# A change to a kernel

A Trainium2 kernel in raw Bass. Each change is traced through the code before it is run; then its result is given, and at the end why.

## The inputs

The reference program's inputs, by name, type and shape:

~~~text
x: float32 [1024, 512]
src: int32 [33792]
dst: int32 [33792]
edge_attr_128: float32 [33792, 128]
L0_gnn_weight: float32 [512, 512]
L0_gnn_bias: float32 [512]
L1_gnn_W1: float32 [512, 640]
L1_gnn_b1: float32 [512]
L1_gnn_W2: float32 [512, 512]
L1_gnn_b2: float32 [512]
L1_gnn_W_ih: float32 [1536, 512]
L1_gnn_W_hh: float32 [1536, 512]
L1_gnn_b_ih: float32 [1536]
L1_gnn_b_hh: float32 [1536]
L1_gnn_gamma: float32 [512]
L1_gnn_beta: float32 [512]
L1_gnn_run_mean: float32 [512]
L1_gnn_run_var: float32 [512]
L2_gnn_W: float32 [512, 1536]
L3_gnn_wc: float32 [512, 512]
L3_gnn_wn: float32 [512, 512]
L3_gnn_bias: float32 [512]
~~~

## The kernel

This version passes the check below. Parts that the changes do not touch are left out, as marked.

~~~python
from contextlib import ExitStack
import concourse.bass as bass
from concourse import mybir
# ... lines 4 to 9 stand in the diff
U16 = mybir.dt.uint16
AX_X = mybir.AxisListType.X
P = 128
KB = 256
EPS = 1e-5
FAR = 1.0e6
BIG = 1.0e30
TINY = 1.0e-30
def gnn_kernel(nc, x, x_t, src_t, dst_t, attr_t, w0, b0, w1h_t, w1e_t, b1, w2_t, b2, wih_t, whh_t,
               bih, bhh, gamma, beta, run_mean, run_var, wqkv, wc, wn, b3, out):
    N, D = x.shape
    EA, E = attr_t.shape
    NB = N // P
    KD = D // P
    SUPER = 2
    TILES = E // P
    SUPERS = TILES // SUPER
    RING = 4
    NV = -(-(SUPERS + NB - 1) // RING) * RING
    TURNS = NV // RING
    NT = NV * SUPER
    H = 8
    DH = D // H
    assert EA == P and TILES * P == E and TILES % SUPER == 0 and SUPER == 2 and N == 2 * 512 and D == 512
    p_dram = nc.dram_tensor("messages_dram", [N, D], F32, kind="Internal").ap()
    with ExitStack() as ctx:
        def sb(name, shape, dt):
# ... lines 37 to 43 stand in the diff
            return at(kb, n * width / KB).rearrange("p (a b) -> p a b", a=n)
        ct = rows(0, NB, N)
        xn = rows(32, NB, D)
        b0_s, b1_s = at(48, 2), at(50, 2)
        brz_s, bhh_rz = at(52, 4), at(56, 4)
        bin_s, bhn_s = at(60, 2), at(62, 2)
        bn_a, bn_b = at(64, 2), at(66, 2)
        mean_s, var_s = at(68, 2), at(70, 2)
        y_s = rows(72, 2, D)
# ... lines 53 to 74 stand in the diff
        agg_t = rows(120, KD, N)
        m_t = rows(92, KD, N)
        indeg_row = at(162, 4)[0:1, :]
        rz_s = rows(120, 2, 2 * D)
        n_s = rows(128, 2, D)
        d_s = rows(132, 2, D)
        x2t = rows(76, KD, N)
        q_t = rows(92, KD, N)
        k_t = rows(108, KD, N)
        v_s = rows(124, NB, D)
        wk_s, wv_s, wc_s = rows(140, KD, D), rows(148, KD, D), rows(156, KD, D)
# ... lines 86 to 90 left out
        prob_t = rows(180, 2, N)
        att = rows(76, NB, D)
        x3t = rows(92, KD, N)
        bet = rows(108, NB, D)
        ident = sb("ident", [P, P], F32)
        ones = sb("ones", [P, P], F32)
        node_h = sb("node_h", [P, N], F16)
        node_f = sb("node_f", [P, P], F32)
        visit_f = sb("visit_f", [P, NV], F32)
        dst_v = sb("dst_v", [P, NV, SUPER], F32)
        src_v = sb("src_v", [P, NV, SUPER], F32)
# ... lines 102 to 108 stand in the diff
        first_i = sb("first_i", [P, NB], I32)
        first_f = sb("first_f", [P, NB], F32)
        hits = sb("hits", [P, 1], F32)
        covered = sb("covered", [P, 1], F32)
        open_f = sb("open_f", [P, 1], F32)
        open_p = sb("open_p", [P, 1], F32)
        rounds_f = sb("rounds_f", [P, 1], F32)
        rounds_i = sb("rounds_i", [P, 1], I32)
        idx = sb("idx", [P, RING, SUPER], I32)
        eps_s = sb("eps_s", [P, 1], F32)
        dinv = sb("dinv", [P, NB], F32)
        indeg = sb("indeg", [P, NB], F32)
# ... lines 121 to 131 left out
        ps = ctx.enter_context(nc.psum_tensor("ps", [P, 8, 512], F32))
        phase = sem("phase")
        s_edges, s_x, s_xt, s_w0, s_bias, s_w1h, s_w1e, s_w2 = (sem(f"loaded_{n}") for n in
            ("edges", "x", "xt", "w0", "bias", "w1h", "w1e", "w2"))
        s_whh, s_wih, s_wq, s_wkv, s_wcn = (sem(f"loaded_{n}") for n in ("whh", "wih", "wq", "wkv", "wcn"))
        s_attr = [sem(f"attr_loaded_{u}") for u in range(RING)]
        s_gath = [sem(f"gathered_{u}") for u in range(RING)]
        s_pw = [sem(f"messages_stored_{u}") for u in range(4)]
        s_out = [sem(f"out_stored_{u}") for u in range(2)]
        const_set = sem("const_set")
        dve_step = sem("dve_step")
        act_step = sem("act_step")
        pool_step = sem("pool_step")
        idx_set = sem("idx_set")
        xb_set = sem("xb_set")
# ... lines 147 to 160 stand in the diff
        s_mm, s_low, s_exp, s_prob, s_tr, s_tout, s_pv, s_att = (sem(n) for n in
            ("score_mm", "low_set", "exp_set", "prob_set", "prob_tr", "prob_t_set", "pv_mm", "att_set"))
        bet_mm, bet_out, l3_mm, l3_y, x3b_set = (sem(n) for n in ("bet_mm", "bet_out", "l3_mm", "l3_y", "x3b_set"))
        def end_phase(eng, n):
            eng.drain().then_inc(phase, 1)
            eng.wait_ge(phase, 4 * n)
        def rounds(eng, body):
            eng.wait_ge(plan_set, 1)
            n = eng.value_load(rounds_i[0:1, 0:1], min_val=1, max_val=NB)
            with eng.Fori(0, NB) as r:
                with eng.If(r < n):
# ... lines 172 to 174 left out
        def _(sp):
            sp.dma_start(edge_i[:, 0, :], dst_t).then_inc(s_edges, 16)
            sp.dma_start(edge_i[:, 1, :], src_t).then_inc(s_edges, 16)
            sp.dma_start(w0_s, w0.rearrange("(k p) n -> p k n", p=P)).then_inc(s_w0, 16)
            sp.dma_start(xt, x_t.rearrange("(k p) n -> p k n", p=P)).then_inc(s_xt, 16)
            sp.dma_start(xn, x.rearrange("(b p) n -> p b n", p=P)).then_inc(s_x, 16)
            for dest, vec in ((b0_s, b0), (b1_s, b1), (brz_s, bih[0:2 * D]), (bhh_rz, bhh[0:2 * D]),
                              (bin_s, bih[2 * D:3 * D]), (bhn_s, bhh[2 * D:3 * D]), (bn_a, gamma),
                              (bn_b, beta), (mean_s, run_mean), (var_s, run_var), (b3_s[:], b3)):
# ... lines 184 to 199 stand in the diff
                        v = turn * RING + u
                        first = sp.value_load(tile_i[0:1, bass.ds(v, 1)], min_val=0, max_val=SUPERS - 1)
                        sp.wait_ge(attr_mm, r * NT + v * SUPER + 2)
# ... lines 203 to 209 stand in the diff
            sp.wait_ge(gate_mm, NB)
            sp.dma_start(wk_s, wqkv[:, D:2 * D].rearrange("(k p) n -> p k n", p=P)).then_inc(s_wkv, 16)
            sp.dma_start(wv_s, wqkv[:, 2 * D:3 * D].rearrange("(k p) n -> p k n", p=P)).then_inc(s_wkv, 16)
            sp.dma_start(wc_s, wc.rearrange("(k p) n -> p k n", p=P)).then_inc(s_wcn, 16)
            sp.dma_start(wn_s, wn.rearrange("(k p) n -> p k n", p=P)).then_inc(s_wcn, 16)
            for i in range(NB):
                sp.wait_ge(x_set, 3 * NB + i + 1)
                sp.dma_start(out[i * P:(i + 1) * P, :], xn[:, i, :]).then_inc(s_out[i % 2], 16)
            for u in range(2):
                sp.wait_ge(s_out[u], 16 * (NB // 2))
        @block.gpsimd
        def _(pool):
            pool.memset(ident[:], 0.0).then_inc(pool_step, 1)
# ... lines 223 to 228 stand in the diff
            pool.tensor_copy(node_f[:], iota_i[:, 0:P]).then_inc(const_set, 1)
            pool.tensor_copy(visit_f[:], iota_i[:, 0:NV]).then_inc(const_set, 1)
            pool.tensor_copy(node_h[:], iota_i).then_inc(const_set, 1)
            pool.wait_ge(s_x, 16)
            pool.wait_ge(s_bias, 12 * 16)
# ... lines 234 to 239 stand in the diff
                pool.wait_ge(s_pw[u], 32)
            def gather_round(r):
                with pool.Fori(0, TURNS) as turn:
# ... lines 243 to 253 stand in the diff
                                in_offset=bass.IndirectOffsetOnAxis(ap=idx[:, u, j:j + 1], axis=0),
                            ).then_inc(s_gath[u], 16)
            rounds(pool, gather_round)
            end_phase(pool, 3)
            end_phase(pool, 4)
            end_phase(pool, 5)
            end_phase(pool, 6)
        @block.scalar
        def _(act):
            def layer_std(n):
                act.wait_ge(var_set, n + 1)
                act.activation(std[:, n:n + 1], mv[:, n, 1:2], ACT.Sqrt, bias=eps_s[:, 0:1]).then_inc(std_set, 1)
            def turned(n, dest, bank):
                act.wait_ge(t_mm, n + 1)
                i = n % NB
                act.activation(dest[:, :, i * P:(i + 1) * P],
                               ps[:, bank, :].rearrange("p (k n) -> p k n", k=KD), ACT.Copy).then_inc(t_out, 1)
# ... lines 271 to 294 stand in the diff
                        for j in range(SUPER):
# ... lines 296 to 302 stand in the diff
                turned(NB + b, agg_t, b % 2)
            act.activation(var_s, var_s, ACT.Sqrt, bias=eps_s[:, 0:1]).then_inc(bn_std, 1)
            for c in range(2):
                act.wait_ge(row_mm, c + 1)
                act.activation(indeg_row[0:1, c * 512:(c + 1) * 512], ps[0:1, 2 + c, :], ACT.Copy).then_inc(row_out, 1)
            for g in range(2 * KD):
                act.wait_ge(mt_mm, g + 1)
                act.activation(m_t[:, g % KD, (g // KD) * 512:(g // KD + 1) * 512], ps[:, 4 + g % 4, :], ACT.Copy)\
# ... lines 311 to 322 left out
            for i in range(NB):
                act.wait_ge(cn_mm, i + 1)
                act.activation(cnt_n[:, i, :], ps[:, 2 + 2 * (i % 2):4 + 2 * (i % 2), :].rearrange("p a n -> p (a n)"),
                               ACT.Copy, accum_out=outdeg[:, i:i + 1]).then_inc(cn_out, 1)
            for g in range(4 * KD + NB):
                act.wait_ge(qkv_mm, g + 1)
                bank = ps[:, 6 + g % 2, :]
                if g < 2 * KD:
                    act.activation(q_t[:, g % KD, (g // KD) * 512:(g // KD + 1) * 512], bank, ACT.Copy,
                                   scale=-float(DH) ** -0.5).then_inc(qkv_out, 1)
# ... lines 333 to 336 left out
                else:
                    act.activation(v_s[:, g - 4 * KD, :], bank, ACT.Copy).then_inc(qkv_out, 1)
# ... lines 339 to 356 left out
            for i in range(NB + 2):
# ... lines 358 to 361 left out
                if i >= 2:
                    act.wait_ge(bet_mm, i - 1)
                    act.activation(bet[:, i - 2, :], ps[:, 2 + i % 2, :], ACT.Copy).then_inc(bet_out, 1)
            for i in range(NB):
                layer_std(3 * NB + i)
        @block.tensor
        def _(pe):
            def turn_block(n, source, bank, free=None):
# ... lines 370 to 376 stand in the diff
            pe.wait_ge(s_xt, 16)
            for i in range(NB):
                if i >= 4:
                    pe.wait_ge(sup_out, i - 3)
                for k in range(KD):
                    mm = pe.matmul(ps[:, i % 4, :], xt[:, k, i * P:(i + 1) * P], w0_s[:, k, :],
                                   start=(k == 0), stop=(k == KD - 1))
# ... lines 384 to 409 stand in the diff
            for i in range(NB + 4):
                if i < NB:
                    if i >= 4:
# ... lines 413 to 421 stand in the diff
                    pe.wait_ge(x_set, n + 1)
                    if n >= 2:
                        pe.wait_ge(t_out, n - 1)
                    turn_block(n, xn, 4 + n % 2)
                if i >= 4:
                    n = i - 4
                    pe.wait_ge(t_out, n + 1)
                    if n >= 2:
                        pe.wait_ge(p_out, n - 1)
                    for k in range(KD):
                        mm = pe.matmul(ps[:, 6 + n % 2, :], xt[:, k, n * P:(n + 1) * P], w1h_s[:, k, :],
                                       start=(k == 0), stop=(k == KD - 1))
# ... lines 434 to 441 stand in the diff
                    slot = n // SUPER % RING
                    if n % SUPER == 0:
                        pe.wait_ge(s_attr[slot], (r * TURNS + turn + n // (RING * SUPER)) * 16 + 16)
                    pe.wait_ge(pre_set, t + 5)
                    pe.matmul(ps[:, n % 4, :], attr_s[:, slot, (n % SUPER) * P:(n % SUPER + 1) * P], w1e_s,
                              start=True, stop=True).then_inc(attr_mm, 1)
                def body(turn, last):
                    for n in range(RING * SUPER):
# ... lines 450 to 463 stand in the diff
                    body(turn, False)
                body(TURNS - 1, True)
            rounds(pe, edge_round)
            end_phase(pe, 3)
            for b in range(NB):
                if b >= 2:
                    pe.wait_ge(t_out, NB + b - 1)
                turn_block(NB + b, agg, b % 2)
            for b in range(NB):
                mm = pe.transpose(ps[0:1, 2 + b // 4, (b % 4) * P:(b % 4 + 1) * P], indeg[:, b:b + 1], ident[:])
                if b % 4 == 3:
                    mm.then_inc(row_mm, 1)
            pe.wait_ge(s_w2, 16)
# ... lines 477 to 488 left out
            pe.wait_ge(s_whh, 16)
            pe.wait_ge(s_wih, 32)
            pe.wait_ge(mt_out, 2 * KD)
            for i in range(NB):
# ... lines 493 to 502 left out
                for k in range(KD):
                    wih = wih_a if k < 2 else wih_b
                    for c in range(3):
                        mm = pe.matmul(ps[:, q + c, :], m_t[:, k, s], wih[:, k % 2, c * D:(c + 1) * D],
                                       start=(k == 0 and c == 2), stop=(k == KD - 1))
                mm.then_inc(gate_mm, 1)
# ... lines 509 to 513 left out
            for i in range(NB):
                if i >= 2:
                    pe.wait_ge(cn_out, i - 1)
                for b in range(NB):
                    mm = pe.transpose(ps[:, 2 + 2 * (i % 2) + b // 4, (b % 4) * P:(b % 4 + 1) * P],
                                      ct[:, b, i * P:(i + 1) * P], ident[:])
                mm.then_inc(cn_mm, 1)
            pe.wait_ge(t_out, 3 * NB)
            pe.wait_ge(s_wq, 16)
            for g in range(4 * KD + NB):
# ... lines 524 to 527 left out
                for k in range(KD):
                    if g < 4 * KD:
                        w = wq_s if g < 2 * KD else wk_s
                        n = g % (2 * KD)
                        mm = pe.matmul(ps[:, 6 + g % 2, :], w[:, k, (n % KD) * P:(n % KD + 1) * P],
                                       x2t[:, k, (n // KD) * 512:(n // KD + 1) * 512], start=(k == 0), stop=(k == KD - 1))
                    else:
                        i = g - 4 * KD
                        mm = pe.matmul(ps[:, 6 + g % 2, :], x2t[:, k, i * P:(i + 1) * P], wv_s[:, k, :],
                                       start=(k == 0), stop=(k == KD - 1))
                mm.then_inc(qkv_mm, 1)
            end_phase(pe, 5)
            def scores(u):
# ... lines 541 to 544 left out
                for c in range(2):
                    mm = pe.matmul(ps[:, 2 * (u % 2) + c, :], q_t[o:o + DH, h // 2, i * P:(i + 1) * P],
                                   k_t[o:o + DH, h // 2, c * 512:(c + 1) * 512], start=True, stop=True)
                mm.then_inc(s_mm, 1)
            def turn_probs(u):
# ... lines 550 to 552 left out
                for b in range(NB):
                    mm = pe.transpose(ps[:, 4 + b // 4, (b % 4) * P:(b % 4 + 1) * P],
                                      prob[:, u % 2, b * P:(b + 1) * P], ident[:])
                mm.then_inc(s_tr, 1)
            def weigh(u):
# ... lines 558 to 561 left out
                for b in range(NB):
                    mm = pe.matmul(ps[:, 6 + h % 2, i * DH:(i + 1) * DH], prob_t[:, u % 2, b * P:(b + 1) * P],
                                   v_s[:, b, h * DH:(h + 1) * DH], start=(b == 0), stop=(b == NB - 1))
                mm.then_inc(s_pv, 1)
# ... lines 566 to 575 left out
            for i in range(NB + 1):
# ... lines 577 to 581 left out
                if i:
# ... lines 583 to 586 left out
                    for k in range(KD):
                        mm = pe.matmul(ps[:, 2 + n % 2, :], x3t[:, k, n * P:(n + 1) * P], wn_s[:, k, :],
                                       start=(k == 0), stop=(k == KD - 1))
                    mm.then_inc(bet_mm, 1)
            for i in range(NB):
# ... lines 592 to 596 left out
                for b in range(NB):
                    if i == 0:
                        pe.wait_ge(bet_out, b + 1)
                    mm = pe.matmul(ps[:, 5 + 2 * (i % 2), :], ct[:, b, i * P:(i + 1) * P], bet[:, b, :],
                                   start=(b == 0), stop=(b == NB - 1))
                mm.then_inc(l3_mm, 1)
        @block.vector
        def _(dve):
            done = [0]
            def link(ins):
                done[0] += 1
                ins.then_inc(dve_step, 1)
                dve.wait_ge(dve_step, done[0])
# ... lines 610 to 612 left out
            def norm_apply(n):
                dve.wait_ge(std_set, n + 1)
                link(dve.reciprocal(rstd[:, n:n + 1], std[:, n:n + 1]))
                dve.tensor_scalar(xn[:, n % NB, :], y_s[:, n % 2, :], mv[:, n, 0:1], rstd[:, n:n + 1],
                                  ALU.subtract, ALU.mult).then_inc(x_set, 1)
            flat = lambda t: t[:, :, :].rearrange("p v j -> p (v j)")
            dve.memset(flat(dst_f)[:, TILES:NT], FAR)
            dve.memset(flat(src_f)[:, TILES:NT], 0.0)
# ... lines 621 to 623 left out
            for b in range(1, NB):
                dve.tensor_scalar(flat(rel), flat(dst_f), float(b * P), 0.0, ALU.is_lt, ALU.add,
                                  accum_out=below[:, b - 1:b]).then_inc(below_set, 1)
                dve.wait_ge(below_set, b)
            dve.wait_ge(below_sum, 1)
            link(dve.tensor_copy(first_i[:, 0:NB - 1], ps[:, 6, 0:NB - 1]))
# ... lines 630 to 636 stand in the diff
            link(dve.tensor_scalar(blk[:], visit_f[:], first_f[:, 0:1], None, ALU.is_ge))
            for b in range(2, NB):
                link(dve.scalar_tensor_tensor(blk[:], visit_f[:], first_f[:, b - 1:b], blk[:], ALU.is_ge, ALU.add))
            link(dve.memset(dst_v[:], 0.0))
            link(dve.memset(src_v[:], 0.0))
            for b in range(NB):
                link(dve.tensor_scalar(is_k, blk[:], float(b), None, ALU.is_equal))
                mask = is_k[:, b:NV].unsqueeze(2).broadcast_to([P, NV - b, SUPER])
                for a_f, a_v in ((dst_f, dst_v), (src_f, src_v)):
                    link(dve.tensor_tensor(plan_t[:, b:NV, :], a_f[:, 0:NV - b, :], mask, ALU.mult))
                    link(dve.tensor_tensor(a_v[:, b:NV, :], a_v[:, b:NV, :], plan_t[:, b:NV, :], ALU.add))
            blk_b = blk[:].unsqueeze(2).broadcast_to([P, NV, SUPER])
            link(dve.scalar_tensor_tensor(rel[:], blk_b, -float(P), dst_v[:], ALU.mult, ALU.add))
            link(dve.tensor_scalar(flat(plan_t), flat(rel), 0.0, None, ALU.is_ge))
            dve.scalar_tensor_tensor(flat(plan_t), flat(rel), float(P), flat(plan_t), ALU.is_lt, ALU.mult,
                                     accum_out=hits[:]).then_inc(hits_set, 1)
            dve.wait_ge(hits_sum, 1)
            link(dve.tensor_scalar(covered[:], ps[:, 7, 0:1], float(E), None, ALU.is_equal))
            link(dve.tensor_scalar(open_f[:], covered[:], -1.0, 1.0, ALU.mult, ALU.add))
            link(dve.tensor_scalar(open_p[:], open_f[:], -float(P), None, ALU.mult))
            link(dve.tensor_scalar(rounds_f[:], open_f[:], float(NB - 1), 1.0, ALU.mult, ALU.add))
            link(dve.tensor_copy(rounds_i[:], rounds_f[:]))
# ... lines 659 to 720 stand in the diff
                if n >= 4:
                    dve.wait_ge(s_pw[n % 4], 16)
                dve.tensor_tensor(p_s[:, n % 4, :], ps[:, 6 + n % 2, :], b1_s, ALU.add).then_inc(p_out, 1)
            for i in range(NB + 4):
                if i < NB:
# ... lines 726 to 728 left out
                    dve.scalar_tensor_tensor(y_s[:, i % 2, :], ps[:, i % 4, :], dinv[:, i:i + 1], xn[:, i, :],
                                             ALU.mult, ALU.add).then_inc(y_set, 1)
                    dve.wait_ge(y_set, i + 1)
                    norm_stats(i)
                if 1 <= i <= NB:
                    norm_apply(i - 1)
                if i >= 4:
                    messages(i - 4)
# ... lines 737 to 772 stand in the diff
            link(dve.reciprocal(var_s, var_s))
            link(dve.tensor_tensor(bn_a, bn_a, var_s, ALU.mult))
            link(dve.tensor_tensor(mean_s, mean_s, bn_a, ALU.mult))
            link(dve.tensor_tensor(bn_b, bn_b, mean_s, ALU.subtract))
            for i in range(NB + 1):
                if i < NB:
# ... lines 779 to 781 left out
                    dve.tensor_tensor(rz, ps[:, q:q + 2, :].rearrange("p a n -> p (a n)"), brz_s, ALU.add)\
# ... lines 783 to 785 left out
                    dve.sem_inc(gate_free, 1)
                    dve.wait_ge(rz_set, i + 1)
                    link(dve.tensor_tensor(new, new, rz[:, 0:D], ALU.mult))
                    dve.tensor_tensor(new, new, dif, ALU.add).then_inc(n_pre, 1)
# ... lines 790 to 802 left out
            for i in range(NB):
                dve.tensor_scalar(no_edge[:, i, :], cnt_n[:, i, :], 0.0, BIG, ALU.is_equal, ALU.mult).then_inc(mask_out, 1)
            end_phase(dve, 5)
            def lowest(u):
# ... lines 807 to 809 left out
                dve.tensor_tensor_reduce(out=logit[:, u % 2, :],
                                         in0=ps[:, 2 * (u % 2):2 * (u % 2) + 2, :].rearrange("p a n -> p (a n)"),
                                         in1=no_edge[:, u % NB, :], scale=1.0, scalar=3.0e38, op0=ALU.add,
                                         op1=ALU.min, accum_out=low[:, u:u + 1]).then_inc(s_low, 1)
            def probs(u):
# ... lines 815 to 817 left out
                dve.scalar_tensor_tensor(prob[:, u % 2, :], logit[:, u % 2, :], 1.0, cnt_n[:, u % NB, :], ALU.mult,
                                         ALU.mult, accum_out=den[:, u:u + 1]).then_inc(s_prob, 1)
            def head_out(h):
# ... lines 821 to 824 left out
                dve.tensor_tensor(att[:, :, h * DH:(h + 1) * DH], ps[:, 6 + h % 2, :].rearrange("p (i f) -> p i f", i=NB),
                                  rden[:, c].unsqueeze(2).broadcast_to([P, NB, DH]), ALU.mult).then_inc(s_att, 1)
# ... lines 827 to 847 left out
            for i in range(NB + 1):
                if i < NB:
# ... lines 850 to 858 left out
                    dve.tensor_tensor(y, y, ps[:, 4 + 2 * (i % 2), :], ALU.add).then_inc(l3_y, 1)
# ... lines 860 to 865 left out
def kernel(**inputs):
# ... lines 867 to 876 left out
    tiles = a("src").shape[0] // 128
# ... lines 878 to 913 left out
~~~

## The check

Each version is built for the chip and then run in the instruction-level simulator with its race detector on. The run must end, and the outputs must be finite and agree with the reference within bounds. A version can fail by a data race, a semaphore race, a deadlock, NaN or inf, wrong values, a read of memory that it has not written, or a refusal by the build. The simulator fills memory that was never written with NaN and refuses most reads of bytes that still belong to an earlier tile.

## Change 1, to the kernel above

~~~diff
--- before.py
+++ after.py
@@ -4,6 +4,7 @@
 ALU = mybir.AluOpType
 ACT = mybir.ActivationFunctionType
 F32 = mybir.dt.float32
+F32R = mybir.dt.float32r
 F16 = mybir.dt.float16
 BF16 = mybir.dt.bfloat16
 I32 = mybir.dt.int32
@@ -37,7 +38,10 @@
             return ctx.enter_context(nc.sbuf_tensor(name, shape, dt))
         def sem(name):
             return ctx.enter_context(nc.semaphore(name))
+        base = -(-nc.sbuf_base // 64) * 64
         arena = sb("arena", [P, 190 * KB], F32)
+        def fast(name, kb, shape):
+            return nc.alloc_sbuf_tensor_at(name, shape, F32R, offset=base + int(kb * 1024))
         def at(kb, size_kb):
             return arena[:, int(kb * KB):int((kb + size_kb) * KB)]
         def rows(kb, n, width):
@@ -53,22 +57,26 @@
         xt = rows(76, KD, N)
         sup = rows(92, NB, D)
         w0_s = rows(108, KD, D)
-        adj = rows(116, NB, N)
-        oh_src = at(116, 8).bitcast(BF16).rearrange("p (v j n) -> p v j n", v=2, j=SUPER)
-        oh_dst = at(124, 1).bitcast(BF16).rearrange("p (v j n) -> p v j n", v=2, j=SUPER)
+        adj_r = fast("adj_r", 116, [P, NB, N])
+        sup_hi = fast("sup_hi", 164, [P, NB, D])
+        sup_lo = fast("sup_lo", 92, [P, NB, D])
+        oh_src = at(164, 16).bitcast(BF16).rearrange("p (v j n) -> p v j n", v=RING, j=SUPER)
+        oh_dst = at(180, 2).bitcast(BF16).rearrange("p (v j n) -> p v j n", v=RING, j=SUPER)
         iota_i = at(186, 4).bitcast(I32)
         edge_i = at(126, 3)[:, 0:2 * TILES].bitcast(I32).rearrange("p (a t) -> p a t", a=2)
         dst_f, src_f, plan_t = (at(kb, 2)[:, 0:NT].rearrange("p (v j) -> p v j", j=SUPER) for kb in (129, 131, 133))
         tile_f, is_k = at(135, 1)[:, 0:NV], at(136, 1)[:, 0:NV]
         w1h_s = rows(148, KD, D)
         p_s = rows(156, 4, D)
-        w1e_s = at(164, 2)
+        w1e_s = at(186, 2)
         w2_s = rows(166, KD, D)
         agg = rows(92, NB, D)
         attr_s = rows(108, RING, SUPER * P)
         gath = at(112, 16).rearrange("p (v j n) -> p v j n", v=RING, j=SUPER)
         msg = rows(128, 4, D)
-        oh_edge = rows(136, 4, P)
+        msg_hi = fast("msg_hi", 136, [P, 4, D])
+        msg_lo = fast("msg_lo", 144, [P, 4, D])
+        oh_edge = fast("oh_edge", 152, [P, 2, 4, P])
         whh_s = rows(138, KD, 3 * D)
         wih_a = rows(174, 2, 3 * D)
         wih_b = rows(108, 2, 3 * D)
@@ -102,7 +110,11 @@
         src_i = sb("src_i", [P, NV, SUPER], I32)
         rel = sb("rel", [P, NV, SUPER], F32)
         blk = sb("blk", [P, NV], F32)
-        blk_r = sb("blk_r", [P, NV], F32)
+        end_f = sb("end_f", [P, NB], F32)
+        end_i = sb("end_i", [P, NB], I32)
+        last_i = sb("last_i", [P, NV], I32)
+        zero_s = sb("zero_s", [P, 1], F32)
+        ones_r = sb("ones_r", [P, 2], F32R)
         blk_i = sb("blk_i", [P, NV], I32)
         tile_i = sb("tile_i", [P, NV], I32)
         below = sb("below", [P, NB], F32)
@@ -147,14 +159,17 @@
         below_set, below_sum, hits_set, hits_sum = (sem(n) for n in ("below_set", "below_sum", "hits_set", "hits_sum"))
         plan_set = sem("plan_set")
         rounds_done = sem("rounds_done")
+        gather_step = sem("gather_step")
+        act_round = sem("act_round")
         sup_mm, sup_out = sem("sup_mm"), sem("sup_out")
-        onehot_set, count_mm, count_added, tables_set, edge_tables_set = (sem(n) for n in
-            ("onehot_set", "count_mm", "count_added", "tables_set", "edge_tables_set"))
+        seed_mm, onehot_set, count_mm, count_free, ct_set, tables_set, edge_tables_set = (sem(n) for n in
+            ("seed_mm", "onehot_set", "count_mm", "count_free", "ct_set", "tables_set", "edge_tables_set"))
         adj_set, deg_mm, dinv_std, dinv_set, sup_scaled = (sem(n) for n in ("adj_set", "deg_mm", "dinv_std", "dinv_set", "sup_scaled"))
+        sup_split = sem("sup_split")
         l0_mm, y_set, var_set, std_set, x_set = (sem(n) for n in ("l0_mm", "y_set", "var_set", "std_set", "x_set"))
         t_mm, t_out, p_mm, p_out = (sem(n) for n in ("t_mm", "t_out", "p_mm", "p_out"))
-        attr_mm, pre_set, msg_set, edge_hot, agg_mm, agg_added = (sem(n) for n in
-            ("attr_mm", "pre_set", "msg_set", "edge_hot", "agg_mm", "agg_added"))
+        attr_mm, pre_set, hi_set, lo_set, edge_hot, agg_mm, agg_free, agg_out = (sem(n) for n in
+            ("attr_mm", "pre_set", "hi_set", "lo_set", "edge_hot", "agg_mm", "agg_free", "agg_out"))
         row_mm, row_out, mt_mm, mt_out, gate_mm, rz_pre, rz_set, n_pre, n_set, gate_free, bn_std = (sem(n) for n in
             ("row_mm", "row_out", "mt_mm", "mt_out", "gate_mm", "rz_pre", "rz_set", "n_pre", "n_set", "gate_free", "bn_std"))
         qkv_mm, qkv_out, cn_mm, cn_out, mask_out = (sem(n) for n in ("qkv_mm", "qkv_out", "cn_mm", "cn_out", "mask_out"))
@@ -184,16 +199,12 @@
                 sp.dma_start(dest, vec.partition_broadcast(P)).then_inc(s_bias, 16)
             sp.dma_start(b2_row[:], b2.rearrange("(a n) -> a n", a=1)).then_inc(s_bias, 16)
             sp.dma_start(w1h_s, w1h_t.rearrange("(k p) n -> p k n", p=P)).then_inc(s_w1h, 16)
+            sp.wait_ge(const_set, 7)
             sp.dma_start(w1e_s, w1e_t).then_inc(s_w1e, 16)
-            sp.dma_start(w2_s, w2_t.rearrange("(k p) n -> p k n", p=P)).then_inc(s_w2, 16)
-            sp.dma_start(wih_a, wih_t[0:2 * P, :].rearrange("(k p) n -> p k n", p=P)).then_inc(s_wih, 16)
             for i in range(NB):
                 sp.wait_ge(p_out, i + 1)
                 sp.dma_start(p_dram[i * P:(i + 1) * P, :], p_s[:, i % 4, :]).then_inc(s_pw[i % 4], 16)
             sp.wait_ge(phase, 8)
-            for u in range(4):
-                sp.wait_ge(s_pw[u], 32)
-            sp.dma_start(whh_s, whh_t.rearrange("(k p) n -> p k n", p=P)).then_inc(s_whh, 16)
             def edge_round(r):
                 with sp.Fori(0, TURNS) as turn:
                     for u in range(RING):
@@ -203,7 +214,10 @@
                         sp.dma_start(attr_s[:, u, :], attr_t[:, bass.ds(first * (SUPER * P), SUPER * P)])\
                           .then_inc(s_attr[u], 16)
             rounds(sp, edge_round)
+            sp.dma_start(w2_s, w2_t.rearrange("(k p) n -> p k n", p=P)).then_inc(s_w2, 16)
+            sp.dma_start(wih_a, wih_t[0:2 * P, :].rearrange("(k p) n -> p k n", p=P)).then_inc(s_wih, 16)
             sp.wait_ge(phase, 12)
+            sp.dma_start(whh_s, whh_t.rearrange("(k p) n -> p k n", p=P)).then_inc(s_whh, 16)
             sp.dma_start(wih_b, wih_t[2 * P:4 * P, :].rearrange("(k p) n -> p k n", p=P)).then_inc(s_wih, 16)
             sp.wait_ge(mt_mm, 2 * KD)
             sp.dma_start(wq_s, wqkv[:, 0:D].rearrange("(k p) n -> p k n", p=P)).then_inc(s_wq, 16)
@@ -223,6 +237,7 @@
             pool.iota(iota_i, pattern=[[1, N]], base=0, channel_multiplier=0).then_inc(pool_step, 1)
             pool.memset(ones[:], 1.0).then_inc(const_set, 1)
             pool.memset(eps_s[:], EPS).then_inc(const_set, 1)
+            pool.memset(zero_s[:], 0.0).then_inc(const_set, 1)
             pool.wait_ge(pool_step, 2)
             pool.affine_select(out=ident[:], in_=ident[:], compare_op=ALU.not_equal, fill=1.0, base=0,
                                pattern=[[-1, P]], channel_multiplier=1).then_inc(const_set, 1)
@@ -234,6 +249,12 @@
             for i in range(NB):
                 pool.tensor_tensor(xn[:, i, :], xn[:, i, :], b0_s, ALU.add).then_inc(xb_set, 1)
             pool.tensor_tensor(brz_s, brz_s, bhh_rz, ALU.add).then_inc(xb_set, 1)
+            for b in range(NB):
+                pool.wait_ge(ct_set, b + 1)
+                pool.tensor_scalar(adj_r[:, b, :], ct[:, b, :], 1.0, None, ALU.min).then_inc(pool_step, 1)
+                pool.wait_ge(pool_step, 3 + b)
+                pool.tensor_tensor(adj_r[:, b, b * P:(b + 1) * P], adj_r[:, b, b * P:(b + 1) * P].bitcast(F32), ident[:], ALU.add)\
+                    .then_inc(adj_set, 1)
             end_phase(pool, 1)
             end_phase(pool, 2)
             for u in range(4):
@@ -243,11 +264,11 @@
                     for u in range(RING):
                         v = turn * RING + u
                         pool.wait_ge(pre_set, r * NT + v * SUPER + 2)
-                        pool.sem_inc(pool_step, 1)
+                        pool.sem_inc(gather_step, 1)
                         pool.tensor_copy(idx[:, u, :], src_i[:, bass.ds(v, 1), :].rearrange("p a j -> p (a j)"))\
                             .then_inc(idx_set, 1)
                         pool.wait_ge(idx_set, r * NV + v + 1)
-                        pool.sem_inc(pool_step, 1)
+                        pool.sem_inc(gather_step, 1)
                         for j in range(SUPER):
                             pool.indirect_dma_start(
                                 out=gath[:, u, j, :], out_offset=None, in_=p_dram,
@@ -271,24 +292,44 @@
             for i in range(NB):
                 act.wait_ge(sup_mm, i + 1)
                 act.activation(sup[:, i, :], ps[:, i % 4, :], ACT.Copy).then_inc(sup_out, 1)
+            def place(b):
+                return ps[:, 2 * (b % 4):2 * (b % 4) + 2, :].rearrange("p a n -> p (a n)")
+            act.wait_ge(seed_mm, 1)
+            for b in range(4):
+                act.activation(place(b), zero_s[:, 0:1].broadcast_to([P, N]), ACT.Copy).then_inc(count_free, 1)
+            act.wait_ge(plan_set, 1)
+            for b in range(NB):
+                end = act.value_load(end_i[0:1, b:b + 1], min_val=0, max_val=NB * NV)
+                act.wait_ge(count_mm, end + RING)
+                act.activation(ct[:, b, :], place(b), ACT.Copy, accum_out=indeg[:, b:b + 1]).then_inc(ct_set, 1)
+                if b < 4:
+                    act.wait_ge(ct_set, b + 1)
+                    act.activation(place(b), zero_s[:, 0:1].broadcast_to([P, N]), ACT.Copy).then_inc(count_free, 1)
             end_phase(act, 1)
-            for b in range(NB):
-                if b:
-                    act.wait_ge(act_step, b)
-                act.activation(rows(156, 1, N)[:, 0, :], ct[:, b, :], ACT.Copy, accum_out=indeg[:, b:b + 1])\
-                   .then_inc(act_step, 1)
             act.wait_ge(deg_mm, 1)
-            act.activation(dinv[:], ps[:, 7, 0:NB], ACT.Sqrt).then_inc(dinv_std, 1)
+            act.activation(dinv[:], ps[:, 7, 0:2 * NB].rearrange("p (i c) -> p i c", c=2)[:, :, 0], ACT.Sqrt)\
+               .then_inc(dinv_std, 1)
             act.wait_ge(dinv_set, 1)
             for b in range(NB):
-                act.activation(sup[:, b, :], sup[:, b, :], ACT.Copy, scale=dinv[:, b:b + 1]).then_inc(sup_scaled, 1)
+                act.activation(sup_hi[:, b, :], sup[:, b, :], ACT.Copy, scale=dinv[:, b:b + 1]).then_inc(sup_scaled, 1)
             for i in range(NB + 2):
                 if i < NB:
                     layer_std(i)
                 if i >= 2:
                     turned(i - 2, xt, 4 + i % 2)
             end_phase(act, 2)
+            act.wait_ge(seed_mm, 2)
+            for b in range(4):
+                act.activation(ps[:, 4 + b, :], zero_s[:, 0:1].broadcast_to([P, D]), ACT.Copy).then_inc(agg_free, 1)
             def relu_round(r):
+                def flush(v, b):
+                    act.wait_ge(agg_mm, r * NT + v * SUPER + SUPER + 8)
+                    act.sem_inc(act_round, 1)
+                    bank = ps[:, bass.ds(b % 4 + 4, 1), :].rearrange("p a n -> p (a n)")
+                    act.activation(arena[:, bass.ds(b * D + 92 * KB, D)], bank, ACT.Copy).then_inc(agg_out, 1)
+                    act.wait_ge(agg_out, b + 1)
+                    act.sem_inc(act_round, 1)
+                    act.activation(bank, zero_s[:, 0:1].broadcast_to([P, D]), ACT.Copy).then_inc(agg_free, 1)
                 with act.Fori(0, TURNS) as turn:
                     for u in range(RING):
                         v = turn * RING + u
@@ -296,7 +337,13 @@
                             t = r * NT + v * SUPER + j
                             n = SUPER * u + j
                             act.wait_ge(pre_set, t + 9)
-                            act.activation(msg[:, n % 4, :], msg[:, n % 4, :], ACT.Relu).then_inc(msg_set, 1)
+                            act.wait_ge(agg_mm, t + 5)
+                            act.activation(msg_hi[:, n % 4, :], msg[:, n % 4, :], ACT.Relu).then_inc(hi_set, 1)
+                        ended = act.value_load(last_i[0:1, bass.ds(v, 1)], min_val=0, max_val=NB)
+                        with act.If(ended > 0):
+                            flush(v - 2, ended - 1)
+                final = act.value_load(blk_i[0:1, NV - 1:NV], min_val=0, max_val=NB - 1)
+                flush(NV - 1, final + r)
             rounds(act, relu_round)
             end_phase(act, 3)
             for b in range(NB):
@@ -370,7 +417,7 @@
                 for k in range(KD):
                     mm = pe.transpose(ps[:, bank, k * P:(k + 1) * P], source[:, n % NB, k * P:(k + 1) * P], ident[:])
                 mm.then_inc(t_mm, 1)
-            pe.wait_ge(const_set, 6)
+            pe.wait_ge(const_set, 7)
             pe.wait_ge(below_set, NB - 1)
             pe.matmul(ps[:, 6, 0:NB - 1], ones[:], below[:, 0:NB - 1], start=True, stop=True).then_inc(below_sum, 1)
             pe.wait_ge(s_w0, 16)
@@ -384,26 +431,31 @@
                 mm.then_inc(sup_mm, 1)
             pe.wait_ge(hits_set, 1)
             pe.matmul(ps[:, 7, 0:1], ones[:], hits[:], start=True, stop=True).then_inc(hits_sum, 1)
-            pe.sem_inc(count_mm, 2)
+            pe.sem_inc(count_mm, RING)
             pe.wait_ge(sup_out, NB)
+            pe.wait_ge(hits_sum, 2)
+            for bank in range(8):
+                mm = pe.matmul(ps[:, bank, :], ident[:], w0_s[:, 0, :], start=True, stop=True)
+            mm.then_inc(seed_mm, 1)
             def count_round(r):
                 with pe.Fori(0, TURNS) as turn:
                     for u in range(RING):
-                        g = r * NV + turn * RING + u
-                        pe.wait_ge(onehot_set, g + 1)
-                        pe.wait_ge(count_added, g + 1)
+                        v = turn * RING + u
+                        b = pe.snap(pe.value_load(blk_i[0:1, bass.ds(v, 1)], min_val=0, max_val=NB - 1) + r)
+                        pe.wait_ge(onehot_set, r * NV + v + 1)
+                        pe.wait_ge(count_free, b + 1)
                         for j in range(SUPER):
                             for c in range(2):
-                                mm = pe.matmul(ps[:, 2 * (u % 2) + c, :], oh_dst[:, u % 2, j, :],
-                                               oh_src[:, u % 2, j, c * 512:(c + 1) * 512],
-                                               start=(j == 0), stop=(j == SUPER - 1))
+                                mm = pe.matmul(ps[:, bass.ds(b % 4 * 2 + c, 1), :].rearrange("p a n -> p (a n)"),
+                                               oh_dst[:, u, j, :], oh_src[:, u, j, c * 512:(c + 1) * 512],
+                                               start=False, stop=False, skip_group_check=True)
                         mm.then_inc(count_mm, 1)
             rounds(pe, count_round)
             end_phase(pe, 1)
             pe.wait_ge(adj_set, NB)
             for i in range(NB):
                 for b in range(NB):
-                    mm = pe.matmul(ps[:, 7, i:i + 1], adj[:, b, i * P:(i + 1) * P], ones[:, 0:1],
+                    mm = pe.matmul(ps[:, 7, 2 * i:2 * i + 2], adj_r[:, b, i * P:(i + 1) * P], ones_r[:],
                                    start=(b == 0), stop=(b == NB - 1))
             mm.then_inc(deg_mm, 1)
             pe.wait_ge(s_w1h, 16)
@@ -413,9 +465,10 @@
                         pe.wait_ge(y_set, i - 3)
                     for b in range(NB):
                         if i == 0:
-                            pe.wait_ge(sup_scaled, b + 1)
-                        mm = pe.matmul(ps[:, i % 4, :], adj[:, b, i * P:(i + 1) * P], sup[:, b, :],
-                                       start=(b == 0), stop=(b == NB - 1))
+                            pe.wait_ge(sup_split, b + 1)
+                        for part in (sup_hi, sup_lo):
+                            mm = pe.matmul(ps[:, i % 4, :], adj_r[:, b, i * P:(i + 1) * P], part[:, b, :],
+                                           start=(b == 0 and part is sup_hi), stop=(b == NB - 1 and part is sup_lo))
                     mm.then_inc(l0_mm, 1)
                 if 2 <= i < NB + 2:
                     n = i - 2
@@ -434,8 +487,11 @@
                     mm.then_inc(p_mm, 1)
             end_phase(pe, 2)
             pe.sem_inc(attr_mm, 8)
-            pe.sem_inc(agg_mm, 4)
+            pe.sem_inc(agg_mm, 8)
             pe.wait_ge(s_w1e, 16)
+            for bank in range(4, 8):
+                mm = pe.matmul(ps[:, bank, :], ident[:], xt[:, 0, 0:512], start=True, stop=True)
+            mm.then_inc(seed_mm, 1)
             def edge_round(r):
                 def attr_products(turn, n):
                     t = r * NT + turn * (RING * SUPER) + n
@@ -450,14 +506,18 @@
                         if n + 3 < RING * SUPER or not last:
                             attr_products(turn, n + 3)
                         t = r * NT + turn * (RING * SUPER) + n
-                        u, j = n // SUPER, n % SUPER
-                        g = r * NV + turn * RING + u
-                        pe.wait_ge(edge_hot, t + 1)
-                        pe.wait_ge(msg_set, t + 1)
-                        if j == 0:
-                            pe.wait_ge(agg_added, g + 1)
-                        pe.matmul(ps[:, 4 + u % 2, :], oh_edge[:, n % 4, :], msg[:, n % 4, :],
-                                  start=(j == 0), stop=(j == SUPER - 1)).then_inc(agg_mm, 1)
+                        if n % SUPER == 0:
+                            v = turn * RING + n // SUPER
+                            b = pe.snap(pe.value_load(blk_i[0:1, bass.ds(v, 1)], min_val=0, max_val=NB - 1) + r)
+                            pe.wait_ge(agg_free, b + 1)
+                        if n % 4 == 0:
+                            pe.wait_ge(edge_hot, (r * TURNS + turn) * 2 + n // 4 + 1)
+                        pe.wait_ge(lo_set, t + 1)
+                        for part in (msg_hi, msg_lo):
+                            mm = pe.matmul(ps[:, bass.ds(b % 4 + 4, 1), :].rearrange("p a n -> p (a n)"),
+                                           oh_edge[:, n // 4, n % 4, :], part[:, n % 4, :], start=False, stop=False,
+                                           skip_group_check=True)
+                        mm.then_inc(agg_mm, 1)
                 for n in range(3):
                     attr_products(0, n)
                 with pe.Fori(0, TURNS - 1) as turn:
@@ -630,7 +690,7 @@
             link(dve.tensor_scalar(first_i[:, 0:NB - 1], first_i[:, 0:NB - 1], (SUPER * P).bit_length() - 1, None,
                                    ALU.logical_shift_right))
             link(dve.tensor_copy(first_f[:, 0:NB - 1], first_i[:, 0:NB - 1]))
-            dve.wait_ge(const_set, 6)
+            dve.wait_ge(const_set, 7)
             for b in range(1, NB):
                 link(dve.tensor_scalar(first_f[:, b - 1:b], first_f[:, b - 1:b], float(SUPERS - 1), float(b),
                                        ALU.min, ALU.add))
@@ -659,62 +719,54 @@
             for a_f, a_v in ((dst_f, dst_v), (src_f, src_v)):
                 link(dve.tensor_scalar(flat(a_v), flat(a_v), covered[:, 0:1], None, ALU.mult))
                 link(dve.scalar_tensor_tensor(flat(a_v), flat(a_f), open_f[:, 0:1], flat(a_v), ALU.mult, ALU.add))
+            link(dve.tensor_scalar(end_f[:, 0:NB - 1], first_f[:, 0:NB - 1], covered[:, 0:1], None, ALU.mult))
+            link(dve.tensor_scalar(end_f[:, NB - 1:NB], covered[:], float(NV), None, ALU.mult))
+            for b in range(NB):
+                link(dve.scalar_tensor_tensor(end_f[:, b:b + 1], open_f[:], float((b + 1) * NV), end_f[:, b:b + 1],
+                                              ALU.mult, ALU.add))
+            link(dve.tensor_copy(end_i[:], end_f[:]))
             link(dve.tensor_scalar(blk[:], blk[:], covered[:, 0:1], None, ALU.mult))
+            link(dve.memset(is_k[:, 0:2], 0.0))
+            link(dve.tensor_tensor(is_k[:, 2:NV], blk[:, 1:NV - 1], blk[:, 0:NV - 2], ALU.subtract))
+            link(dve.tensor_scalar(tile_f, blk[:], 1.0, None, ALU.add))
+            link(dve.tensor_tensor(is_k[:, 2:NV], is_k[:, 2:NV], tile_f[:, 0:NV - 2], ALU.mult))
+            link(dve.tensor_copy(last_i[:], is_k))
+            link(dve.tensor_copy(blk_i[:], blk[:]))
+            link(dve.tensor_copy(ones_r[:], ones[:, 0:2]))
             link(dve.tensor_tensor(tile_f, visit_f[:], blk[:], ALU.subtract))
             link(dve.tensor_scalar(tile_f, tile_f, float(SUPERS - 1), None, ALU.min))
             link(dve.tensor_copy(tile_i[:], tile_f))
             link(dve.tensor_copy(src_i[:], src_v[:]))
             def start_tables():
                 link(dve.scalar_tensor_tensor(rel[:], blk_b, -float(P), dst_v[:], ALU.mult, ALU.add))
-                link(dve.tensor_copy(blk_r[:], blk[:]))
-                link(dve.tensor_copy(blk_i[:], blk_r[:]))
             def next_tables(tables_set, steps):
                 dve.tensor_scalar(rel[:], rel[:], open_p[:, 0:1], None, ALU.add).then_inc(tables_set, 1)
-                dve.tensor_scalar(blk_r[:], blk_r[:], open_f[:, 0:1], None, ALU.add).then_inc(tables_set, 1)
-                dve.wait_ge(tables_set, steps + 2)
-                dve.tensor_copy(blk_i[:], blk_r[:]).then_inc(tables_set, 1)
-                dve.wait_ge(tables_set, steps + 3)
+                dve.wait_ge(tables_set, steps + 1)
                 dve.sem_inc(rounds_done, 1)
             start_tables()
-            dve.memset(ct, 0.0).then_inc(count_added, 2)
+            dve.sem_inc(hits_sum, 1)
             dve.sem_inc(plan_set, 1)
             def count_round(r):
-                def one_hots(turn, n):
-                    v = turn * RING + n
-                    dve.wait_ge(count_mm, r * NV + v + 1)
-                    for j in range(SUPER):
-                        dve.tensor_scalar(oh_dst[:, n % 2, j, :], node_h[:, 0:P], rel[:, bass.ds(v, 1), j], None,
-                                          ALU.is_equal)
-                        ins = dve.tensor_scalar(oh_src[:, n % 2, j, :], node_h[:], src_v[:, bass.ds(v, 1), j], None,
-                                                ALU.is_equal)
-                    ins.then_inc(onehot_set, 1)
-                def body(turn, last):
+                with dve.Fori(0, TURNS) as turn:
                     for n in range(RING):
-                        if n + 1 < RING or not last:
-                            one_hots(turn, n + 1)
                         v = turn * RING + n
-                        b = dve.value_load(blk_i[0:1, bass.ds(v, 1)], min_val=0, max_val=NB - 1)
-                        dve.wait_ge(count_mm, r * NV + v + 3)
-                        dve.wait_ge(count_added, r * NV + v + 2)
-                        place = arena[:, bass.ds(b * N, N)]
-                        dve.tensor_tensor(place, place, ps[:, 2 * (n % 2):2 * (n % 2) + 2, :].rearrange("p a n -> p (a n)"),
-                                          ALU.add).then_inc(count_added, 1)
-                one_hots(0, 0)
-                with dve.Fori(0, TURNS - 1) as turn:
-                    body(turn, False)
-                body(TURNS - 1, True)
-                next_tables(tables_set, r * 3)
+                        dve.wait_ge(count_mm, r * NV + v + 1)
+                        for j in range(SUPER):
+                            dve.tensor_scalar(oh_dst[:, n, j, :], node_h[:, 0:P], rel[:, bass.ds(v, 1), j], None,
+                                              ALU.is_equal)
+                            ins = dve.tensor_scalar(oh_src[:, n, j, :], node_h[:], src_v[:, bass.ds(v, 1), j], None,
+                                                    ALU.is_equal)
+                        ins.then_inc(onehot_set, 1)
+                next_tables(tables_set, r)
             rounds(dve, count_round)
             end_phase(dve, 1)
-            for b in range(NB):
-                dve.tensor_scalar(adj[:, b, :], ct[:, b, :], 1.0, None, ALU.min).then_inc(dve_step, 1)
-                done[0] += 1
-                dve.wait_ge(dve_step, done[0])
-                diag = adj[:, b, b * P:(b + 1) * P]
-                dve.tensor_tensor(diag, diag, ident[:], ALU.add).then_inc(adj_set, 1)
             dve.wait_ge(dinv_std, 1)
             dve.reciprocal(dinv[:], dinv[:]).then_inc(dinv_set, 1)
             dve.wait_ge(dinv_set, 1)
+            for b in range(NB):
+                dve.wait_ge(sup_scaled, b + 1)
+                dve.scalar_tensor_tensor(sup_lo[:, b, :], sup[:, b, :], dinv[:, b:b + 1], sup_hi[:, b, :].bitcast(F32),
+                                         ALU.mult, ALU.subtract).then_inc(sup_split, 1)
             dve.wait_ge(xb_set, NB + 1)
             def messages(n):
                 dve.wait_ge(p_mm, n + 1)
@@ -737,36 +789,39 @@
             end_phase(dve, 2)
             start_tables()
             dve.sem_inc(pre_set, 8)
-            dve.memset(agg, 0.0).then_inc(agg_added, 2)
             def edge_round(r):
-                def tiles(turn, w):
-                    v = turn * RING + w
-                    for j in range(SUPER):
-                        n = (SUPER * w + j) % (RING * SUPER)
-                        t = r * NT + v * SUPER + j
-                        dve.wait_ge(agg_mm, t + 1)
-                        dve.tensor_scalar(oh_edge[:, n % 4, :], node_f[:], rel[:, bass.ds(v, 1), j], None,
-                                          ALU.is_equal).then_inc(edge_hot, 1)
-                        dve.wait_ge(attr_mm, t + 9)
-                        if j == 0:
-                            dve.wait_ge(s_gath[w % RING], (r * TURNS + turn + w // RING) * 32 + 32)
-                        dve.tensor_tensor(msg[:, n % 4, :], ps[:, n % 4, :], gath[:, w % RING, j, :], ALU.add)\
-                           .then_inc(pre_set, 1)
+                def one_hots(turn, k):
+                    t = r * NT + turn * (RING * SUPER) + 4 * k
+                    dve.wait_ge(agg_mm, t + 4)
+                    where = rel[:, bass.ds(turn * RING + k * (4 // SUPER), 4 // SUPER), :]
+                    dve.tensor_tensor(oh_edge[:, k % 2, :, :], node_f[:].unsqueeze(1).broadcast_to([P, 4, P]),
+                                      where.rearrange("p v j -> p (v j)").unsqueeze(2).broadcast_to([P, 4, P]),
+                                      ALU.is_equal).then_inc(edge_hot, 1)
+                def add(turn, n):
+                    t = r * NT + turn * (RING * SUPER) + n
+                    w = n // SUPER
+                    dve.wait_ge(attr_mm, t + 9)
+                    if n % SUPER == 0:
+                        dve.wait_ge(s_gath[w % RING], (r * TURNS + turn + w // RING) * 32 + 32)
+                    dve.tensor_tensor(msg[:, n % 4, :], ps[:, n % 4, :], gath[:, w % RING, n % SUPER, :], ALU.add)\
+                       .then_inc(pre_set, 1)
+                def low_part(turn, n):
+                    t = r * NT + turn * (RING * SUPER) + n
+                    dve.wait_ge(hi_set, t + 1)
+                    dve.scalar_tensor_tensor(msg_lo[:, n % 4, :], msg[:, n % 4, :], 0.0, msg_hi[:, n % 4, :].bitcast(F32),
+                                             ALU.max, ALU.subtract).then_inc(lo_set, 1)
                 def body(turn, last):
-                    for n in range(RING):
-                        if n + 1 < RING or not last:
-                            tiles(turn, n + 1)
-                        v = turn * RING + n
-                        b = dve.value_load(blk_i[0:1, bass.ds(v, 1)], min_val=0, max_val=NB - 1)
-                        dve.wait_ge(agg_mm, r * NT + v * SUPER + 6)
-                        dve.wait_ge(agg_added, r * NV + v + 2)
-                        place = arena[:, bass.ds(b * D + 92 * KB, D)]
-                        dve.tensor_tensor(place, place, ps[:, 4 + n % 2, :], ALU.add).then_inc(agg_added, 1)
-                tiles(0, 0)
+                    for n in range(RING * SUPER):
+                        if n % 4 == 0:
+                            one_hots(turn, n // 4)
+                        if n + 1 < RING * SUPER or not last:
+                            add(turn, n + 1)
+                        low_part(turn, n)
+                add(0, 0)
                 with dve.Fori(0, TURNS - 1) as turn:
                     body(turn, False)
                 body(TURNS - 1, True)
-                next_tables(edge_tables_set, r * 3)
+                next_tables(edge_tables_set, r)
             rounds(dve, edge_round)
             end_phase(dve, 3)
             dve.wait_ge(bn_std, 1)
~~~

### Trace

1. Hunks in order.
 - F32R dtype; `base`, and `fast()` placing F32R tensors over the arena.
 - New map: `adj_r` 116-148, `sup_hi` 164-180, `sup_lo` 92-108, `oh_src` 164-180, `oh_dst` 180-182, `w1e_s` 186-188, `msg_hi` 136-144, `msg_lo` 144-152, `oh_edge` 152-156.
 - New `end_f`, `end_i`, `last_i`, `zero_s`, `ones_r`; `blk_r` gone. New semaphores.
 - SP: `const_set` 7 before w1e; `w2_s`, `wih_a`, `whh_s` loaded later.
 - Pool: `zero_s`, the adjacency, `gather_step`.
 - ACT: zeroing, `ct` evacuation, `sup_hi`, `flush`.
 - PE: seeds, counts and messages accumulated in dynamic banks, split products.
 - DVE: tables, four-slot one-hots, `low_part`; additions from PSUM removed.

2. Does anything live under the new names? `w1e_s` covers `iota_i` (186-190). `const_set` counts ones, eps, zero, ident, `node_f`, `visit_f`, `node_h`: 7, and SP waits for all, so the last read of iota is complete. `adj_r` covers the planning buffers at 126-137. Pool writes it only after `ct_set`, which ACT raises after `plan_set`; the DVE planning operations over those buffers are linked before that. `sup_lo[b]` overwrites `sup[b]` at the same addresses, after `sup_scaled` b+1, elementwise on DVE. `w2_s` 166-174 and `wih_a` 174-186 replace oh_src and sup_hi; SP is past phase 8 by then. `whh_s` 138-162 covers msg_hi, msg_lo, oh_edge and `p_s`; it now follows phase 12, and Pool waited for every `s_pw` before gathering, so the removed waits are covered.

3. Do accumulations with `start=False` add, not overwrite? The Trainium skill's PSUM page states that a matmul without the first flag adds where the written-bit is set, and that ACT writes leave bits alone. `ps[:, bank, :], ident[:], w0_s[:, 0, :], start=True` over all 512 columns of eight banks sets every bit; ACT then writes zeros. The second seed does it for banks 4-7 with finite `xt`. Before the first seed PE waits `sup_out` NB and `hits_sum` 2, the second raised by DVE after its linked reads of banks 6 and 7. No reader of those banks is left.

4. Count ring. `count_mm` starts at 4. DVE for visit v waits v+1: visits 0-3 need 1-4; visit 4 needs 5, so visit 0 is done. PE waits onehot v+1, then `count_free` b+1. ACT gives 4; block 4 needs 5, raised after block 0 is copied, `ct_set` 1 is seen and banks 0-1 are zeroed. ACT waits `count_mm` at end+4, with `end_i[b]` the first visit of block b+1, or (b+1)*NV when uncovered. Starts are min(first, SUPERS-1)+b, strictly rising, so each block has a visit. All eight `ct` blocks are written, which replaces the memset.

5. Pool adjacency: `pool_step` is 2 after iota; block 0 makes 3 and the wait is `3 + b`. The diagonal add waits on the min. The gather's dummy increments moved to `gather_step`, so nothing disturbs the count. Operands are all SBUF, legal for Pool.

6. Degrees: output columns 2i:2i+2 in bank 7, each group finished before the next. The next first flag clears bits, not data, so earlier sums survive. ACT reads column 0 of each pair. `ones_r` is copied by a linked DVE operation before `plan_set`. Adjacency values 0, 1, 2 leave no rounding question, and hi plus lo recovers the scaled features.

7. Edge ring, t=0: `agg_mm` starts at 8. ACT waits t+5=5 before `msg_hi`; at t=4 it waits 9, so tile 0's matmul is done and slot 0 is free. `low_part(t)` waits `hi_set` t+1, which carries that order to `msg_lo`. One-hots at group t wait t+4: t=8 waits 12, so tiles 0-3 are done. PE's `edge_hot` wait is (turn)*2+n//4+1, matching one increment per four tiles.

8. Can `add(t+1)` overwrite `msg` while `low_part(t-3)` still reads it? DVE waits `attr_mm` t+10. PE issues attr(t+1) after main(t-3), which waited `lo_set` t-2. The chain orders them. Pre-add also comes after ACT's read, since low_part waited on `hi_set`.

9. Flush. `last_i[v]` is blk[v-2]+1 when blk changes from v-2 to v-1. With e=v-2 the wait is 2e+10, exactly 8 plus 2(e+1) tiles. `agg_out` b+1 orders copy before zeroing, and `agg_free` becomes b+5. PE's block b+4 starts no earlier than e+4, and its b+5 is met by a flush at ACT visit e+2. That visit needs attr(2e+5), issued before main(2e+2), before any wait for that block. No cycle.

10. Could a block end at NV-2, where the flag would fall at NV? Block 7 starts at most at SUPERS-1+7 = SUPERS+6. It reaches NV-1 only when SUPERS+7 is a multiple of 4. For SUPERS=32, NV=40 and the start is at most 38, flag at 39. So the gap needs SUPERS ≡ 1 mod 4 and block 7 confined to the last super-tile. A narrow risk, in which `agg_out` would never reach its wait.

11. Uncovered graphs: blk is 0, `last_i` is 0, and each round ends with `flush(NV - 1, final + r)`, wait r*NT+2NV+8, all tiles. Offset at most 14*512+92*256, inside the arena. `next_tables` raises `tables_set` once and waits r+1, consistent.

12. Growth per partition is small. Whether the builder accepts overlapping `alloc_sbuf_tensor_at` tensors and the bank expressions with `% 4` is not shown, and the Trainium skill does not say.

13. Forecast: no certain fault found. The riskiest new access is ACT's copy and zeroing of a bank that PE accumulates into; `act.wait_ge(agg_mm, r * NT + v * SUPER + SUPER + 8)` together with `pe.wait_ge(agg_free, b + 1)` closes it. The step 10 tail and builder acceptance keep some doubt. A pass is expected.

Verdict before the run: it passes the check (chance of passing: 77 in 100).

### Result

The version failed with a data race.

~~~text
RaceCondition: Single-core race (core 0)
WRITE(rel) without proper synchronization with prior op READ(rel) which is DVE instruction #651, but this WRITE is only synchronized with DVE instructions through #650.
Prior Instruction I-4980 : DVE TensorScalarPtr out=[dt.bfloat16@arena_set+92160:[[97280, 128], [1, 128]]] in=[dt.float16@node_h_set:[[1024, 128], [1, 128]], dt.float32@rel_set:R[DVE_tmp_4985][[280, 128], [2, 1]]] op0=AluOpType.is_equal reverse0=False op1=AluOpType.bypass reverse1=False apply_transpose=False is_tensor_scalar_addr=False is_scalar_tensor_tensor=False is_tensor_tensor_scan=False negate_second_output=False 
Current Instruction I-5083 : DVE TensorScalarPtr out=[dt.float32@rel_set:[[280, 128], [1, 280]]] in=[dt.float32@rel_set:[[280, 128], [1, 280]], dt.float32@open_p_set:[[1, 128], [1, 1]]] op0=AluOpType.add reverse0=False op1=AluOpType.bypass reverse1=False apply_transpose=False is_tensor_scalar_addr=False is_scalar_tensor_tensor=False is_tensor_tensor_scan=False negate_second_output=False  update:S[tables_set]++1
~~~

## Trying a fix

The message says that DVE instruction #651, a read of `rel`, is not known to be finished when `next_tables` adds `open_p` to `rel`; order is proven only through #650. The read's output starts at bf16 element 92160 of the arena, 180 KB, so it is `oh_dst` slot 0, half j=0. In the last turn, visit NV-1 waits `count_mm` at r*NV+NV. That counter starts at RING, so it proves only visits through NV-5. The one-hots of NV-4, the first in slot 0, to NV-1 stay uncovered. The change removed the PSUM additions, whose last `count_mm` wait covered all visits. A repair needs a wait for the round's last `onehot_set` increment before the write. `edge_round` does not need it: its last `hi_set` wait follows `pre_set` increments issued after the last one-hots.

~~~diff
--- before.py
+++ after.py
@@ -758,4 +758,5 @@
                                                     ALU.is_equal)
                         ins.then_inc(onehot_set, 1)
+                dve.wait_ge(onehot_set, r * NV + NV)
                 next_tables(tables_set, r)
             rounds(dve, count_round)
~~~

Each visit raises `onehot_set` once, on its last DVE read of `rel`, so r*NV+NV is reached exactly when the round's one-hots are finished. PE is not needed for the last of these increments beyond the waits already present, so no cycle arises. The count fits every round. The remaining risk is a second fault in the later phases, such as the dynamic-bank flush or the split products, which this stop hid. Chance of passing: 77 in 100.

The patched version passed the check.

The run confirms that the added wait cures the fault for the check; the patched version was not run on a chip. It takes back nothing of the change. The edge round passed unedited. The forecast misplaces an increment, "on its last DVE read of `rel`": it sits on the `oh_src` operation, which reads `src_v` and follows that read.

## Why change 1 failed

Rule, from the message: program order on DVE does not count as completion. Before the change, `dve.wait_ge(count_mm, r * NV + v + 3)` with a start of 2 asked at the last visit for every product of the round, and so for its one-hots. The Trainium skill's PSUM page calls this queue strict FIFO, and a 1024-column `oh_src` operation separates the last reader from the write.

On a chip. Only the checker objects to this; by the code and the pages no harm to the result on a chip follows (not run).

The trace in hindsight. Step 11 went wrong: "`next_tables` raises `tables_set` once and waits r+1, consistent." It checked the increment count and not whether the write to `rel` follows the reads of `rel`. Step 4 held the needed figure: "visit 4 needs 5, so visit 0 is done". Carried to the final trip, that wait leaves four visits unproved. No step listed the waits lost with the removed additions from PSUM; the edge round lost one too, `dve.wait_ge(agg_mm, r * NT + v * SUPER + 6)`, which had covered its whole round.

Step 7 tested slot reuse at t = 8 and never the last group against `next_tables`. The order holds there without a new wait, as the patched version's pass bears out, so the step is incomplete but not false.

Step 10's tail, possible only where SUPERS is 1 mod 4, stands in the patched version too; no run shows it.

To carry over. When a change removes a loop's last consumer from an engine, or deepens the ring, compute what the final trip's waits still prove complete before any engine, this one included, overwrites what the loop read.
